# Later placement of the final layer-norm work within each pipelined step, with matching reordering of the Vector and Pool tails

A Trainium2 kernel in raw Bass, reviewed for correctness before it was run.

## The reference

~~~python
import numpy as np
import jax
import jax.numpy as jnp
def _softmax(x, axis=-1):
    return jax.nn.softmax(x, axis=axis)
def _gelu(x):
    return jax.nn.gelu(x, approximate=True)
def _silu(x):
    return jax.nn.silu(x)
def _sigmoid(x):
    return jax.nn.sigmoid(x)
def _layernorm(x, axis=-1, eps=1e-05):
    m = jnp.mean(x, axis=axis, keepdims=True)
    v = jnp.var(x, axis=axis, keepdims=True)
    return (x - m) / jnp.sqrt(v + eps)
def _scatter_add(tgt, idx, src, axis=0):
    return tgt.at[idx].add(src)
def _segment_sum(src, seg, n):
    return jax.ops.segment_sum(src, seg, n)
kernel_name = 'mk_adj_resnorm_d2_adj_r2_dcb7cd'
def setup_inputs(seed: int=0):
    np.random.seed(seed)
    _w = jnp.asarray
    def _rec_inputs():
        import jax
        import jax.numpy as jnp
        _gk = jax.random.key(seed)
        x = 7.22e-05 + 1 * jax.random.normal(jax.random.fold_in(_gk, 1), (64, 128, 256), jnp.float32)
        _w = (1.0 + jnp.arange(128, dtype=jnp.float32)) ** (-0.5)
        _w = _w / _w.mean()
        _pij = jnp.clip(0.0625 * _w[:, None] * _w[None, :], 0.0, 1.0)
        _a = jax.random.uniform(jax.random.fold_in(_gk, 2), (64, 128, 128)) < _pij
        _a = jnp.logical_or(_a, jnp.eye(128, dtype=bool))
        _af = _a.astype(jnp.float32)
        _af = _af * jax.random.uniform(jax.random.fold_in(_gk, 3), (64, 128, 128), jnp.float32, 0.05, 1)
        adj = _af
        _nm = jnp.ones((64, 128), dtype=bool)
        nodemask = jnp.where(_nm, 1.0, 0.0).astype(jnp.float32)
        return (x, adj, nodemask)
    x, adj, nodemask = _rec_inputs()
    def _L0_gnn_setup():
        import jax, jax.numpy as jnp
        import numpy as np
        B, N, IN_DIM, ATT_DIM = (2, 4096, 256, 256)
        key = jax.random.key(seed)
        k1, k2, k3, k4 = jax.random.split(key, 4)
        X = jax.random.normal(k1, (B, N, IN_DIM), dtype=jnp.float32)
        adj = jax.random.uniform(k2, (B, N, N), dtype=jnp.float32)
        mask = jnp.ones((B, N), dtype=jnp.float32)
        Wqk = jax.random.normal(k3, (IN_DIM, 2 * ATT_DIM), dtype=jnp.float32) / np.sqrt(IN_DIM)
        Wv = jax.random.normal(k4, (IN_DIM, IN_DIM), dtype=jnp.float32) / np.sqrt(IN_DIM)
        return {'X': X, 'adj': adj, 'mask': mask, 'Wqk': Wqk, 'Wv': Wv}
    _L0_gnn_all = _L0_gnn_setup()
    _L0_gnn_in = {k: v for k, v in _L0_gnn_all.items() if k in ('Wqk', 'Wv')}
    del _L0_gnn_all
    def _L1_gnn_setup():
        import jax, jax.numpy as jnp
        import numpy as np
        EPS_LN = 1e-05
        def hypergraph_conv(x, adj, W, b):
            N, C, _ = adj.shape
            H = (adj != 0).astype(x.dtype)
            w = adj.reshape(N, -1)[:, :C]
            xw = jnp.einsum('ncd,hd->nch', x, W)
            Dn = jnp.einsum('nce,ne->nc', H, w)
            Dn = jnp.where(Dn > 0, 1.0 / Dn, 0.0)
            Be = H.sum(axis=1)
            Be = jnp.where(Be > 0, 1.0 / Be, 0.0)
            m = Be[:, :, None] * jnp.einsum('nce,nch->neh', H, xw)
            out = Dn[:, :, None] * jnp.einsum('nce,neh->nch', H, m)
            return out + b
        def layer_norm(x, g, b):
            mu = jnp.mean(x, axis=-1, keepdims=True)
            var = jnp.var(x, axis=-1, keepdims=True)
            return (x - mu) * jax.lax.rsqrt(var + EPS_LN) * g + b
        key = jax.random.key(seed)
        ks = jax.random.split(key, 4)
        N, C, Din, Dh, Dout = (16, 512, 256, 512, 256)
        x = jax.random.normal(ks[0], (N, C, Din), dtype=jnp.float32)
        adj = jax.random.uniform(ks[1], (N, C, C), dtype=jnp.float32, minval=0.1, maxval=1.0)
        W1 = jax.random.normal(ks[2], (Dh, Din), dtype=jnp.float32) * (1.0 / np.sqrt(Din))
        b1 = jnp.zeros((Dh,), dtype=jnp.float32)
        gamma = jnp.ones((Dh,), dtype=jnp.float32)
        beta = jnp.zeros((Dh,), dtype=jnp.float32)
        W2 = jax.random.normal(ks[3], (Dout, Dh), dtype=jnp.float32) * (1.0 / np.sqrt(Dh))
        b2 = jnp.zeros((Dout,), dtype=jnp.float32)
        return {'x': x, 'adj': adj, 'W1': W1, 'b1': b1, 'gamma': gamma, 'beta': beta, 'W2': W2, 'b2': b2}
    _L1_gnn_all = _L1_gnn_setup()
    _L1_gnn_in = {k: v for k, v in _L1_gnn_all.items() if k in ('W1', 'b1', 'gamma', 'beta', 'W2', 'b2')}
    del _L1_gnn_all
    return {'x': x, 'adj': adj, 'nodemask': nodemask, 'L0_gnn_Wqk': _L0_gnn_in['Wqk'], 'L0_gnn_Wv': _L0_gnn_in['Wv'], 'L1_gnn_W1': _L1_gnn_in['W1'], 'L1_gnn_b1': _L1_gnn_in['b1'], 'L1_gnn_gamma': _L1_gnn_in['gamma'], 'L1_gnn_beta': _L1_gnn_in['beta'], 'L1_gnn_W2': _L1_gnn_in['W2'], 'L1_gnn_b2': _L1_gnn_in['b2']}
def reference(x, adj, nodemask, L0_gnn_Wqk, L0_gnn_Wv, L1_gnn_W1, L1_gnn_b1, L1_gnn_gamma, L1_gnn_beta, L1_gnn_W2, L1_gnn_b2):
    import jax
    import jax.numpy as jnp
    def _L0_gnn_ref(X, adj, mask, Wqk, Wv):
        import jax, jax.numpy as jnp
        import numpy as np
        B, N, IN_DIM, ATT_DIM = (2, 4096, 256, 256)
        qk = X @ Wqk
        q, k = jnp.split(qk, 2, axis=-1)
        v = X @ Wv
        att_dim = q.shape[-1]
        inv_scale = 1.0 / jnp.sqrt(jnp.float32(att_dim))
        k_m = k * mask[:, :, None]
        agg = jnp.einsum('bij,bjd->bid', adj, k_m)
        w = inv_scale * mask * jnp.einsum('bid,bid->bi', q, agg)
        L = jax.nn.softmax(w, axis=1)[:, :, None] * v
        return L
    def _L1_gnn_ref(x, adj, W1, b1, gamma, beta, W2, b2):
        import jax, jax.numpy as jnp
        import numpy as np
        EPS_LN = 1e-05
        def hypergraph_conv(x, adj, W, b):
            N, C, _ = adj.shape
            H = (adj != 0).astype(x.dtype)
            w = adj.reshape(N, -1)[:, :C]
            xw = jnp.einsum('ncd,hd->nch', x, W)
            Dn = jnp.einsum('nce,ne->nc', H, w)
            Dn = jnp.where(Dn > 0, 1.0 / Dn, 0.0)
            Be = H.sum(axis=1)
            Be = jnp.where(Be > 0, 1.0 / Be, 0.0)
            m = Be[:, :, None] * jnp.einsum('nce,nch->neh', H, xw)
            out = Dn[:, :, None] * jnp.einsum('nce,neh->nch', H, m)
            return out + b
        def layer_norm(x, g, b):
            mu = jnp.mean(x, axis=-1, keepdims=True)
            var = jnp.var(x, axis=-1, keepdims=True)
            return (x - mu) * jax.lax.rsqrt(var + EPS_LN) * g + b
        h = jax.nn.relu(hypergraph_conv(x, adj, W1, b1))
        h = layer_norm(h, gamma, beta)
        y = hypergraph_conv(h, adj, W2, b2)
        return y + x
    x = _layernorm(x + _L0_gnn_ref(x, adj, nodemask, L0_gnn_Wqk, L0_gnn_Wv), axis=-1)
    x = _layernorm(x + _L1_gnn_ref(x, adj, L1_gnn_W1, L1_gnn_b1, L1_gnn_gamma, L1_gnn_beta, L1_gnn_W2, L1_gnn_b2), axis=-1)
    return x
_drawn_inputs = setup_inputs
def setup_inputs(seed=0):
    import zlib
    import numpy as np
    out = dict(_drawn_inputs(seed))
    spreads = {'L1_gnn_b1': (0.0, 0.1),
     'L1_gnn_gamma': (1.0, 0.2),
     'L1_gnn_beta': (0.0, 0.1),
     'L1_gnn_b2': (0.0, 0.1)}
    factors = {}
    for name, (base, spread) in spreads.items():
        noise = np.random.default_rng([zlib.crc32(name.encode()), seed]).standard_normal(out[name].shape)
        drawn = base * np.exp(spread * noise) if base else spread * noise
        out[name] = jnp.asarray(drawn.astype(out[name].dtype))
    for name, factor in factors.items():
        out[name] = (out[name] * factor).astype(out[name].dtype)
    return out
~~~

## The kernel before

This version passed the check below.

Parts that the change does not touch are left out, as marked.

~~~python
from contextlib import ExitStack
import concourse.bass as bass
from concourse import mybir
ALU = mybir.AluOpType
ACT = mybir.ActivationFunctionType
F32 = mybir.dt.float32
F32R = mybir.dt.float32r
BF16 = mybir.dt.bfloat16
AX_X = mybir.AxisListType.X
P = 128
EPS = 1e-5
class Group:
    def __init__(self, it, k):
        self.n = it * 2 + k
        self.half = it + k // 2
        self.par = k % 2
def wait(eng, sem, value):
    if isinstance(value, int) and value <= 0:
        return
    eng.wait_ge(sem, value)
def plain(eng, sem):
    eng.wait_ge(sem, 1)
def build_program(nc, x, adj, nodemask, Wqk, Wv, W1, b1, gamma, beta, W2, b2, out):
    B, N, D = x.shape
    DH = W1.shape[0]
    GR = 4
    NG = B // GR
    DC = D // P
    HC = DH // P
    GN = GR * N
    W2N = D + 2
    ALL = (0, 1, 2, 3)
    HALVES = ((0, 1), (2, 3))
    assert N == P and DC == 2 and HC == 4 and GN == 512 and NG % 2 == 0
    with ExitStack() as ctx:
        def sb(name, shape, dt=F32):
            return ctx.enter_context(nc.sbuf_tensor(name, shape, dt))
        def sem(name):
            return ctx.enter_context(nc.semaphore(name))
# ... lines 40 to 124 left out
        ps = ctx.enter_context(nc.psum_tensor("ps", [P, 8, 512], F32))
# ... lines 126 to 134 left out
        LAST_BANK = (0, 1, 2, 3)
        ps_c2 = ps[:, 6:8, :].rearrange("p a (b d) -> p (a b) d", d=D)
        s = {name: sem(name) for name in """
# ... lines 138 to 146 left out
            hmu2_ready hvar_ready hve_ready rs_ready u0_ready u_ready u_hi_ready u_lo_ready
            base0_ready base_ready f_ready st2_ready mv2_ready ve2_ready rstd2_ready nmr_ready y_ready y2_ready
            """.split()}
        x_loaded = [sem("x_loaded_even"), sem("x_loaded_odd")]
# ... lines 151 to 153 left out
        M_LOADS = 3
        block = ctx.enter_context(nc.Block())
        @block.sync
        def _(sp):
            def load(g):
# ... lines 159 to 163 left out
                sp.dma_start(mrow_in[:, g.par], nodemask[rows]).then_inc(m_loaded[g.par], 16)
            def load_over(old, new):
                wait(sp, s["mv1_ready"], old.n + 1)
                wait(sp, s["am_ready"], old.n + 1)
                load(new)
            def store(g):
# ... lines 170 to 203 left out
        def _(pe):
# ... lines 205 to 260 left out
            def transpose_inputs(m):
                pe.wait_ge(x_loaded[m.par], 16 * (m.half + 1))
                wait(pe, s["r1_ready"], m.n * GR)
                for c in range(DC):
                    for k in range(GR):
# ... lines 266 to 268 left out
            def transpose_incidence(m):
                pe.wait_ge(s["hn_ready"], m.n + 1)
                wait(pe, s["rr_ready"], m.n)
                wait(pe, s["ssq_ready"], m.n - 1)
                for k in range(GR):
                    mm = nc.tensor.transpose(ps_ht[:, k, :], hn[:, k, :], ident_bf[:])
# ... lines 275 to 284 left out
            def s_product(n):
                pe.wait_ge(s["tt_ready"], n.n + 1)
                pe.wait_ge(s["xt_ready"], n.n * DC + DC)
                wait(pe, s["u0_ready"], n.n * GR - GR)
                for k in range(GR):
                    for c in range(DC):
# ... lines 291 to 319 left out
            def z_product(g):
                pe.wait_ge(s["gp_ready"], g.n + 1)
                wait(pe, s["u0_ready"], g.n * GR - 1)
                for k in range(GR):
                    pe.wait_ge(s["x1_ready"], g.n * GR + k + 1)
# ... lines 325 to 328 left out
            def w1_product(g):
                for hc in range(HC):
                    if hc == 2:
                        wait(pe, s["f_ready"], g.n * GR - GR)
                    for c in range(DC):
                        if hc == 0:
# ... lines 335 to 441 left out
            w2_beta()
            pe.wait_ge(s["cbeta_ready"], 1)
            pe.wait_ge(s["w2c_ready"], 1)
            step(Group(0, 0), Group(0, 1), Group(0, 2), None)
            step(Group(0, 1), Group(0, 2), Group(0, 3), Group(0, 0))
            with pe.Fori(1, NG // 2 - 1) as it:
                for k in range(2):
                    step(Group(it, k), Group(it, k + 1), Group(it, k + 2), Group(it - 1, k + 1))
            step(Group(0, NG - 2), Group(0, NG - 1), None, Group(0, NG - 3))
            end = Group(0, NG - 1)
            z_product(end)
            w1_product(end)
            c2_last(Group(0, NG - 2), ALL, end)
            w2_last(end)
            for ks in HALVES:
                c2_last(end, ks)
        @block.scalar
        def _(act):
            def zt_high(g):
                act.wait_ge(s["z_done"], g.n + 1)
                for c in range(DC):
                    nc.scalar.copy(zt_hi[:, c, :], ps_zt[:, c, :]).then_inc(s["zt_hi_ready"], 1)
            def t_copy(n):
                act.wait_ge(s["t_done"], n.n + 1)
                nc.scalar.copy(tt[:], ps_xt).then_inc(s["tt_ready"], 1)
            def hidden(g, by_block=False):
                for hc in range(HC):
                    act.wait_ge(s["w1_done"], g.n * HC + hc + 1)
                    if hc == 0:
                        wait(act, s["h_lo0_ready"], g.n)
                    if hc == 1:
                        wait(act, s["h_lo_ready"], g.n * (HC - 1))
                    nc.scalar.activation(h[:, hc, :], ps[:, W1_BANK[hc], :], ACT.Relu,
                                         bias=vec_cols[:, hc:hc + 1]).then_inc(s["h_ready"], 1)
                    act.wait_ge(s["h_ready"], g.n * HC + hc + 1)
                    nc.scalar.copy(h_hi[:, hc, :], h[:, hc, :]).then_inc(s["h_hi_ready"], 1)
                    if by_block:
                        if hc == 0:
                            act.wait_ge(s["q1_ready"], g.n)
                        nc.scalar.activation(sq[:, hc, :], h[:, hc, :], ACT.Square).then_inc(s["sq_ready"], 1)
                if not by_block:
                    wait(act, s["q1_ready"], g.n)
                    nc.scalar.activation(sq[:], h[:], ACT.Square).then_inc(s["sq_ready"], HC)
            def final_norm(g, ks=ALL):
                act.wait_ge(s["nmr_ready"], g.n * GR + ks[-1] + 1)
                if ks[0] == 0:
                    wait(act, stored[g.par], 16 * g.half)
                for k in ks:
                    nc.scalar.activation(y[:, g.par, k, :], f[:, k, :], ACT.Identity, bias=nmr[:, k:k + 1],
                                         scale=rstd2[:, k:k + 1]).then_inc(s["y_ready"], 1)
            def softmax_exp(n):
                act.wait_ge(s["wbias_ready"], n.n + 1)
                nc.scalar.activation(e_row[:], w_row[:], ACT.Exp, bias=w_bias[:], scale=1.0 / 16.0,
                                     accum_out=e_sum[:]).then_inc(s["e_ready"], 1)
            def u_copy(g, ks=ALL, bank=W2_BANK):
                for k in ks:
                    act.wait_ge(s["w2_done"], g.n * GR + k + 1)
                    if k == 0:
                        wait(act, s["u_ready"], g.n * GR)
                    nc.scalar.copy(u0[:, k, :], ps[:, bank[k], 0:W2N]).then_inc(s["u0_ready"], 1)
            def u_high(g):
                act.wait_ge(s["u_ready"], g.n * GR + GR)
                wait(act, s["c2_done"], g.n * GR)
                nc.scalar.copy(u_hi[:], u[:]).then_inc(s["u_hi_ready"], 1)
            def g_copy(n):
                act.wait_ge(s["g_done"], n.n + 1)
                wait(act, s["c2_done"], n.n * GR - GR)
                nc.scalar.copy(gp[:, n.par], ps_s).then_inc(s["gp_ready"], 1)
            def g_high(n):
                act.wait_ge(s["gp_ready"], n.n + 1)
                nc.scalar.copy(gp_hi[:, n.par], gp[:, n.par]).then_inc(s["gp_hi_ready"], 1)
            def xt_copy(m, parts=("xt", "high")):
                if "xt" in parts:
                    for c in range(DC):
                        act.wait_ge(s["xt_done"], m.n * DC + c + 1)
                        nc.scalar.copy(xt[:, c, :], ps_xt[:, c, :]).then_inc(s["xt_ready"], 1)
                if "high" in parts:
                    for c in range(DC):
                        act.wait_ge(s["xt_ready"], m.n * DC + c + 1)
                        nc.scalar.copy(xt_hi[:, c, :], xt[:, c, :]).then_inc(s["xt_hi_ready"], 1)
            def step(g, n, m, last, old):
                zt_high(g)
                t_copy(n)
                if last:
                    u_high(last)
                hidden(g)
                softmax_exp(n)
                if old:
                    final_norm(old)
                u_copy(g, (0,))
                g_copy(n)
                g_high(n)
                u_copy(g, (1, 2))
                if m:
                    xt_copy(m)
                u_copy(g, (3,))
            def w2_scaled():
                act.wait_ge(s["w2_tr"], 1)
                nc.scalar.copy(w2_t, ps[:, 6:8, :].rearrange("p a (b d) -> p (a b) d", d=D)).then_inc(
                    s["w2t_ready"], 1)
                act.wait_ge(s["vec_ready"], 1)
                for hc in range(HC):
                    off = (hc % 2) * D
                    ins = nc.scalar.activation(w2_g[:, hc, :], ps[:, 6 + hc // 2, off:off + D], ACT.Copy,
                                               scale=vec_cols[:, HC + hc:HC + hc + 1])
                ins.then_inc(s["w2g_ready"], 1)
            act.dma_start(wqk_raw[:], Wqk.rearrange("(c p) a -> p c a", p=P)).then_inc(s["wqk_loaded"], 16)
            act.dma_start(wv_raw[:], Wv.rearrange("(c p) a -> p c a", p=P)).then_inc(s["wv_loaded"], 16)
            first = Group(0, 0)
            xt_copy(first, ("xt",))
            act.wait_ge(s["wqk_tr"], 1)
            nc.scalar.copy(wq_t, ps[:, 4, :].rearrange("p (a d) -> p a d", a=DC)).then_inc(s["wqk_copied"], 1)
            xt_copy(first, ("high",))
            act.wait_ge(s["m_done"], 1)
            nc.scalar.copy(m_hi[:], ps[:, 6, :].rearrange("p (a d) -> p a d", a=DC)).then_inc(s["m_hi_ready"], 1)
            act.wait_ge(s["wv_loaded"], 16)
            nc.scalar.copy(wv_hi[:], wv_raw[:]).then_inc(s["wv_hi_ready"], 1)
            act.wait_ge(s["w1_tr"], 1)
            nc.scalar.copy(w1_hi[:], ps[:, 4:6, :]).then_inc(s["w1_hi_ready"], 1)
            t_copy(first)
            w2_scaled()
            softmax_exp(first)
            g_copy(first)
            g_high(first)
            xt_copy(Group(0, 1))
            act.wait_ge(s["w2beta_done"], 1)
            nc.scalar.copy(cbeta[:], ps[:, 5, 0:D]).then_inc(s["cbeta_ready"], 1)
            act.wait_ge(s["consts_ready"], 1)
            act.wait_ge(s["w2c_ready"], 1)
            nc.scalar.copy(w2_hi[:, :, 0:D], w2_c[:]).then_inc(s["w2_hi_ready"], 1)
            step(Group(0, 0), Group(0, 1), Group(0, 2), None, None)
            step(Group(0, 1), Group(0, 2), Group(0, 3), Group(0, 0), None)
            with act.Fori(1, NG // 2 - 1) as it:
                for k in range(2):
                    step(Group(it, k), Group(it, k + 1), Group(it, k + 2), Group(it - 1, k + 1), Group(it - 1, k))
            step(Group(0, NG - 2), Group(0, NG - 1), None, Group(0, NG - 3), Group(0, NG - 4))
            end = Group(0, NG - 1)
            zt_high(end)
            hidden(end, by_block=True)
            final_norm(Group(0, NG - 3))
            u_copy(end, ALL, LAST_BANK)
            final_norm(Group(0, NG - 2))
            final_norm(end, HALVES[0])
        @block.vector
        def _(dve):
            V = nc.vector
            def w1_low():
                dve.wait_ge(s["w1_hi_ready"], 1)
                V.tensor_tensor(w1_lo[:], ps[:, 4:6, :], w1_hi[:].bitcast(F32), ALU.subtract).then_inc(
                    s["w1_lo_ready"], 1)
            def w2_centred():
                dve.wait_ge(s["w2mean_done"], 1)
                dve.wait_ge(s["w2g_ready"], 1)
                V.tensor_tensor(w2_c[:], w2_g, ps[:, 4, 0:D].unsqueeze(1).to_broadcast([P, HC, D]),
                                ALU.subtract).then_inc(s["w2c_ready"], 1)
            def xt_low(m):
                for c in range(DC):
                    dve.wait_ge(s["xt_hi_ready"], m.n * DC + c + 1)
                    V.tensor_tensor(xt_lo[:, c, :], xt[:, c, :], xt_hi[:, c, :].bitcast(F32),
                                    ALU.subtract).then_inc(s["xt_lo_ready"], 1)
            def final_sum(g, ks=ALL):
                part = slice(ks[0], ks[-1] + 1)
                done = g.n * GR + ks[-1] + 1
                dve.wait_ge(s["c2_done"], done)
                dve.wait_ge(s["base_ready"], g.n + 1)
                if ks[0] == 0:
                    wait(dve, s["y_ready"], g.n * GR)
                V.tensor_tensor(f[:, part], ps_c2[:, part], base[:, part], ALU.add).then_inc(s["f_ready"], len(ks))
            def final_stats(g, ks=ALL):
                part = slice(ks[0], ks[-1] + 1)
                done = g.n * GR + ks[-1] + 1
                dve.wait_ge(s["f_ready"], done)
                for k in ks:
                    ins = V.bn_stats(st2[:, k, :], f[:, k, :])
                ins.then_inc(s["st2_ready"], len(ks))
                plain(dve, s["vec_ready"])
                dve.wait_ge(s["st2_ready"], done)
                for k in ks:
                    ins = V.bn_aggr(mv2[:, k, :], st2[:, k, :])
                ins.then_inc(s["mv2_ready"], len(ks))
                dve.wait_ge(s["mv2_ready"], done)
                V.tensor_scalar(ve2[:, part], mv2[:, part, 1], EPS, None, ALU.add).then_inc(s["ve2_ready"], len(ks))
            def final_bias(g, ks=ALL):
                part = slice(ks[0], ks[-1] + 1)
                dve.wait_ge(s["rstd2_ready"], g.n * GR + ks[-1] + 1)
# ... lines 627 to 633 left out
            def incidence(m):
                dve.wait_ge(a_loaded[m.par], 16 * (m.half + 1))
                wait(dve, s["pn_ready"], m.n)
                wait(dve, s["ht_done"], m.n)
                V.tensor_scalar(hn[:], a_in[:, m.par], 0.0, None, ALU.not_equal).then_inc(s["hn_ready"], 1)
            def edge_sizes(n):
                dve.wait_ge(s["ht_done"], n.n + 1)
                wait(dve, s["g_done"], n.n)
                V.tensor_copy(ht[:], ps_ht).then_inc(s["ht_ready"], 1)
                dve.wait_ge(s["ht_ready"], n.n + 1)
# ... lines 644 to 659 left out
            def hidden_low(g, hc):
                dve.wait_ge(s["h_hi_ready"], g.n * HC + hc + 1)
                V.tensor_tensor(h_lo[:, hc, :], h[:, hc, :], h_hi[:, hc, :].bitcast(F32),
                                ALU.subtract).then_inc(s["h_lo_ready"], 1)
            def dots(n):
                dve.wait_ge(s["am_ready"], n.n + 1)
                dve.wait_ge(s["s_done"], n.n + 1)
                for k in range(GR):
                    V.tensor_tensor_reduce(dot_junk[:, k, :], ps_s[:, k, :], am[:, k, :], 1.0, 0.0, ALU.mult, ALU.add,
                                           w_col[:, k:k + 1]).then_inc(s["w_ready"], 1)
            def r_scale(n):
                dve.wait_ge(s["pt_done"], n.n + 1)
                dve.wait_ge(s["be_ready"], n.n + 1)
                V.tensor_tensor(rr[:], ps_pt, be[:].unsqueeze(2).to_broadcast([P, GR, N]),
                                ALU.mult).then_inc(s["rr_ready"], 1)
            def softmax_max(n):
                dve.wait_ge(s["wt_done"], n.n + 1)
                V.tensor_tensor(w_row[:], ps[0:GR, 2, 0:N], mrow_in[:, n.par], ALU.mult).then_inc(s["wrow_ready"], 1)
                dve.wait_ge(s["wrow_ready"], n.n + 1)
                V.tensor_reduce(w_max[:], w_row[:], AX_X, ALU.max).then_inc(s["wmax_ready"], 1)
                dve.wait_ge(s["wmax_ready"], n.n + 1)
                V.tensor_scalar(w_bias[:], w_max[:], -1.0 / 16.0, None, ALU.mult).then_inc(s["wbias_ready"], 1)
            def softmax_scale(n):
                dve.wait_ge(s["e_ready"], n.n + 1)
                V.reciprocal(e_inv[:], e_sum[:]).then_inc(s["einv_ready"], 1)
                dve.wait_ge(s["einv_ready"], n.n + 1)
                V.tensor_scalar(p_row[:], e_row[:], e_inv[:], None, ALU.mult).then_inc(s["prow_ready"], 1)
            def residual(n):
                dve.wait_ge(s["pcol_done"], n.n + 1)
                V.tensor_copy(p_col[:], ps[:, 2, N:N + GR]).then_inc(s["pcol_ready"], 1)
                dve.wait_ge(s["pcol_ready"], n.n + 1)
                for k in range(GR):
                    dve.wait_ge(s["v_done"], n.n * GR + k + 1)
                    V.scalar_tensor_tensor(out=r1[:, k, :], in0=ps_v[:, k, :], scalar=p_col[:, k:k + 1],
                                           in1=x_in[:, n.par, k, :], op0=ALU.mult,
                                           op1=ALU.add).then_inc(s["r1_ready"], 1)
            def x1_stats(n):
                for k in range(GR):
                    dve.wait_ge(s["r1_ready"], n.n * GR + k + 1)
                    V.bn_stats(st1[:, k, :], r1[:, k, :]).then_inc(s["st1_ready"], 1)
            def x1_aggregate(n):
                plain(dve, s["vec_ready"])
                dve.wait_ge(s["st1_ready"], n.n * GR + GR)
                for k in range(GR):
                    ins = V.bn_aggr(mv1[:, k, :], st1[:, k, :])
                ins.then_inc(s["mv1_ready"], 1)
                dve.wait_ge(s["mv1_ready"], n.n + 1)
                V.tensor_scalar(ve1[:], mv1[:, :, 1], EPS, None, ALU.add).then_inc(s["ve1_ready"], 1)
            def x1_apply(n):
                dve.wait_ge(s["rstd1_ready"], n.n + 1)
                wait(dve, s["base_ready"], n.n - 1)
                for k in range(GR):
                    V.tensor_scalar(x1[:, n.par, k, :], r1[:, k, :], mv1[:, k, 0:1], rstd1[:, k:k + 1],
                                    ALU.subtract, ALU.mult).then_inc(s["x1_ready"], 1)
            def square_sums(g, q_t):
                dve.wait_ge(s["qt_done"], g.n + 1)
                V.tensor_reduce(ssq[:], q_t, AX_X, ALU.add).then_inc(s["ssq_ready"], 1)
            def square_blocks(g, half):
                dve.wait_ge(s["sq_ready"], g.n * HC + 2 * half + 2)
                V.tensor_tensor(q1[:, half, :], sq[:, 2 * half, :], sq[:, 2 * half + 1, :], ALU.add).then_inc(
                    s["q1_ready"], 1)
                if half == 1:
                    dve.wait_ge(s["q1_ready"], g.n + 2)
                    V.tensor_tensor(q[:], q1[:, 0, :], q1[:, 1, :], ALU.add).then_inc(s["q_ready"], 1)
            def hidden_stats(g, ks=ALL):
                part = slice(ks[0], ks[-1] + 1)
                done = g.n * GR + ks[-1] + 1
                dve.wait_ge(s["u0_ready"], done)
                V.scalar_tensor_tensor(out=hmu2[:, part], in0=u0[:, part, D], scalar=-1.0, in1=u0[:, part, D],
                                       op0=ALU.mult, op1=ALU.mult).then_inc(s["hmu2_ready"], len(ks))
                dve.wait_ge(s["hmu2_ready"], done)
                V.scalar_tensor_tensor(out=hvar[:, part], in0=ssq[:, part], scalar=1.0 / DH, in1=hmu2[:, part],
                                       op0=ALU.mult, op1=ALU.add).then_inc(s["hvar_ready"], len(ks))
                dve.wait_ge(s["hvar_ready"], done)
                V.tensor_scalar(hve[:, part], hvar[:, part], 0.0, EPS, ALU.max, ALU.add).then_inc(
                    s["hve_ready"], len(ks))
            def u_rows(g, ks=ALL, before=None):
                dve.wait_ge(s["rs_ready"], g.n * GR + ks[-1] + 1)
                if before:
                    dve.wait_ge(s["c2_done"], before.n * GR + GR)
                elif ks[0] == 0:
                    wait(dve, s["u_lo_ready"], g.n)
                for k in ks:
                    V.scalar_tensor_tensor(out=u[:, k, :], in0=u0[:, k, 0:D], scalar=rs[:, k:k + 1], in1=cbeta[:],
                                           op0=ALU.mult, op1=ALU.add).then_inc(s["u_ready"], 1)
            def step(g, n, m, last, old):
                zt_low(g)
                if old:
                    final_sum(old)
                if last:
                    u_rows(last)
                degrees(n)
                edge_sizes(n)
                if old:
                    final_stats(old)
                hidden_low(g, 1)
                hidden_low(g, 2)
                dots(n)
                softmax_max(n)
                hidden_low(g, 3)
                r_scale(n)
                if old:
                    final_bias(old)
                softmax_scale(n)
                if m:
                    incidence(m)
                residual(n)
                x1_stats(n)
                x1_aggregate(n)
                x1_apply(n)
                if m:
                    xt_low(m)
                square_sums(g, ps_qt)
                hidden_stats(g)
            first = Group(0, 0)
            dve.wait_ge(s["wqk_tr"], 2)
            V.tensor_copy(wk_t, ps[:, 5, :].rearrange("p (a d) -> p a d", a=DC)).then_inc(s["wqk_copied"], 1)
            incidence(first)
            xt_low(first)
            edge_sizes(first)
            dve.wait_ge(s["m_hi_ready"], 1)
            V.tensor_tensor(m_lo[:], ps[:, 6, :].rearrange("p (a d) -> p a d", a=DC), m_hi[:].bitcast(F32),
                            ALU.subtract).then_inc(s["m_lo_ready"], 1)
            dve.wait_ge(s["vec_tr"], 1)
            V.tensor_copy(vec_cols[:], ps[:, 7, 0:3 * HC]).then_inc(s["vec_ready"], 1)
            degrees(first)
            w1_low()
            dots(first)
            softmax_max(first)
            r_scale(first)
            softmax_scale(first)
            incidence(Group(0, 1))
            residual(first)
            x1_stats(first)
            x1_aggregate(first)
            w2_centred()
            x1_apply(first)
            xt_low(Group(0, 1))
            dve.wait_ge(s["cbeta_ready"], 1)
            step(Group(0, 0), Group(0, 1), Group(0, 2), None, None)
            step(Group(0, 1), Group(0, 2), Group(0, 3), Group(0, 0), None)
            with dve.Fori(1, NG // 2 - 1) as it:
                for k in range(2):
                    step(Group(it, k), Group(it, k + 1), Group(it, k + 2), Group(it - 1, k + 1), Group(it - 1, k))
            step(Group(0, NG - 2), Group(0, NG - 1), None, Group(0, NG - 3), Group(0, NG - 4))
            end = Group(0, NG - 1)
            zt_low(end)
            final_sum(Group(0, NG - 3))
            u_rows(Group(0, NG - 2))
            final_stats(Group(0, NG - 3))
            hidden_low(end, 1)
            final_bias(Group(0, NG - 3))
            square_blocks(end, 0)
            hidden_low(end, 2)
            final_sum(Group(0, NG - 2))
            hidden_low(end, 3)
            square_blocks(end, 1)
            final_stats(Group(0, NG - 2))
            square_sums(end, ps[:, 4, :].rearrange("p (g n) -> p g n", g=GR))
            for ks in HALVES:
                hidden_stats(end, ks)
            final_bias(Group(0, NG - 2))
            for ks in HALVES:
                u_rows(end, ks, Group(0, NG - 2))
            for ks in HALVES:
                final_sum(end, ks)
                final_stats(end, ks)
            final_bias(end, HALVES[0])
            dve.wait_ge(s["rstd2_ready"], end.n * GR + GR)
            dve.wait_ge(stored[end.par], 16 * end.half)
            for k in HALVES[1]:
                V.tensor_scalar(y[:, end.par, k, :], f[:, k, :], mv2[:, k, 0:1], rstd2[:, k:k + 1], ALU.subtract,
                                ALU.mult).then_inc(s["y2_ready"], 1)
        @block.gpsimd
        def _(pool):
            Q = nc.gpsimd
            def setup():
                Q.memset(ident[:], 0.0).then_inc(s["ident_zero"], 1)
                pool.wait_ge(s["ident_zero"], 1)
                Q.affine_select(out=ident[:], in_=ident[:], compare_op=ALU.not_equal, fill=1.0, base=0,
                                pattern=[[-1, P]], channel_multiplier=1).then_inc(s["ident_ready"], 1)
                pool.wait_ge(s["ident_ready"], 1)
                Q.memset(ones[:], 1.0)
                Q.memset(neg_half[:], -0.5)
                Q.tensor_copy(ident_bf[:], ident[:]).then_inc(s["ones_ready"], 1)
                Q.memset(w2_hi[:, :, D:W2N].bitcast(F32), 1.0 / DH)
                Q.memset(w2_lo[:, :, D:W2N].bitcast(F32), 0.0)
                Q.memset(ones_mean[:], 1.0 / DH).then_inc(s["consts_ready"], 1)
            def weight_parts():
                pool.wait_ge(s["wv_hi_ready"], 1)
                Q.tensor_tensor(wv_lo[:], wv_raw[:], wv_hi[:].bitcast(F32), ALU.subtract).then_inc(s["wv_lo_ready"], 1)
                pool.wait_ge(s["vec_ready"], 1)
                Q.tensor_tensor(beta_rows, vec_cols[:, 2 * HC:3 * HC].unsqueeze(2).to_broadcast([P, HC, P]),
                                ones[:].unsqueeze(1).to_broadcast([P, HC, P]), ALU.mult).then_inc(s["beta_ready"], 1)
            def w2_low():
                pool.wait_ge(s["w2_hi_ready"], 1)
                Q.tensor_tensor(w2_lo[:, :, 0:D], w2_c[:], w2_hi[:, :, 0:D].bitcast(F32),
                                ALU.subtract).then_inc(s["w2_lo_ready"], 1)
            def masked_adj(n):
                pool.wait_ge(m_loaded[n.par], 16 * M_LOADS * (n.half + 1))
                wait(pool, s["w_ready"], n.n * GR)
                Q.tensor_tensor(am[:], a_in[:, n.par], mask_in[:, n.par], ALU.mult).then_inc(s["am_ready"], 1)
            def base_rows_0(g):
                pool.wait_ge(s["x1_ready"], g.n * GR + GR)
                Q.tensor_tensor(base0[:], x1[:, g.par], b2_rows[:].unsqueeze(1).to_broadcast([P, GR, D]),
                                ALU.add).then_inc(s["base0_ready"], 1)
            def base_rows(g):
                pool.wait_ge(s["base0_ready"], g.n + 1)
                wait(pool, s["f_ready"], g.n * GR)
                Q.tensor_tensor(base[:], base0[:], x1[:, g.par], ALU.add).then_inc(s["base_ready"], 1)
            def final_rstd(g, ks=ALL):
                part = slice(ks[0], ks[-1] + 1)
                pool.wait_ge(s["ve2_ready"], g.n * GR + ks[-1] + 1)
                if ks[0] == 0:
                    wait(pool, s["y_ready"], g.n * GR)
                Q.tensor_tensor(rstd2[:, part], ve2[:, part], neg_half[:, part], ALU.pow).then_inc(
                    s["rstd2_ready"], len(ks))
            def edge_weights(n):
                pool.wait_ge(m_loaded[n.par], 16 * M_LOADS * (n.half + 1))
                pool.wait_ge(s["hn_ready"], n.n + 1)
                wait(pool, s["deg_ready"], n.n)
                Q.tensor_tensor(he[:], hn[:], edge_in[:, n.par], ALU.mult).then_inc(s["he_ready"], 1)
            def scaled_incidence(n):
                pool.wait_ge(s["dn_ready"], n.n + 1)
                wait(pool, s["pt_done"], n.n)
                Q.tensor_tensor(pn[:], hn[:], dn[:].unsqueeze(2).to_broadcast([P, GR, N]),
                                ALU.mult).then_inc(s["pn_ready"], 1)
            def square_blocks(g):
                pool.wait_ge(s["sq_ready"], g.n * HC + HC)
                Q.tensor_tensor(q1[:], sq[:, 0:2, :], sq[:, 2:4, :], ALU.add).then_inc(s["q1_ready"], 1)
                pool.wait_ge(s["q1_ready"], g.n + 1)
                wait(pool, s["qt_done"], g.n)
                Q.tensor_tensor(q[:], q1[:, 0, :], q1[:, 1, :], ALU.add).then_inc(s["q_ready"], 1)
            def hidden_low_0(g):
                pool.wait_ge(s["h_hi_ready"], g.n * HC + 1)
                Q.tensor_tensor(h_lo[:, 0, :], h[:, 0, :], h_hi[:, 0, :].bitcast(F32),
                                ALU.subtract).then_inc(s["h_lo0_ready"], 1)
            def u_low(g):
                pool.wait_ge(s["u_hi_ready"], g.n + 1)
                Q.tensor_tensor(u_lo[:], u[:], u_hi[:].bitcast(F32), ALU.subtract).then_inc(s["u_lo_ready"], 1)
            def g_low(n):
                pool.wait_ge(s["gp_hi_ready"], n.n + 1)
                Q.tensor_tensor(gp_lo[:, n.par], gp[:, n.par], gp_hi[:, n.par].bitcast(F32),
                                ALU.subtract).then_inc(s["gp_lo_ready"], 1)
            def hidden_rstd(g, ks=ALL):
                part = slice(ks[0], ks[-1] + 1)
                pool.wait_ge(s["hve_ready"], g.n * GR + ks[-1] + 1)
                if ks[0] == 0:
                    wait(pool, s["u_ready"], g.n * GR)
                Q.tensor_tensor(rs[:, part], hve[:, part], neg_half[:, part], ALU.pow).then_inc(
                    s["rs_ready"], len(ks))
            def x1_rstd(n):
                pool.wait_ge(s["ve1_ready"], n.n + 1)
                Q.tensor_tensor(rstd1[:], ve1[:], neg_half[:], ALU.pow).then_inc(s["rstd1_ready"], 1)
            def step(g, n, last, old):
                edge_weights(n)
                masked_adj(n)
                if last:
                    u_low(last)
                scaled_incidence(n)
                hidden_low_0(g)
                if old:
                    final_rstd(old)
                if last:
                    base_rows_0(last)
                    base_rows(last)
                square_blocks(g)
                x1_rstd(n)
                g_low(n)
                hidden_rstd(g)
            setup()
            first = Group(0, 0)
            edge_weights(first)
            weight_parts()
            scaled_incidence(first)
            masked_adj(first)
            x1_rstd(first)
            g_low(first)
            w2_low()
            pool.wait_ge(s["b2_loaded"], 16)
            step(Group(0, 0), Group(0, 1), None, None)
            step(Group(0, 1), Group(0, 2), Group(0, 0), None)
            with pool.Fori(1, NG // 2 - 1) as it:
                for k in range(2):
                    step(Group(it, k), Group(it, k + 1), Group(it - 1, k + 1), Group(it - 1, k))
            step(Group(0, NG - 2), Group(0, NG - 1), Group(0, NG - 3), Group(0, NG - 4))
            end = Group(0, NG - 1)
            hidden_low_0(end)
            final_rstd(Group(0, NG - 3))
            base_rows_0(Group(0, NG - 2))
            base_rows(Group(0, NG - 2))
            final_rstd(Group(0, NG - 2))
            base_rows_0(end)
            for ks in HALVES:
                hidden_rstd(end, ks)
            base_rows(end)
            for ks in HALVES:
                final_rstd(end, ks)
_INS = ['x', 'adj', 'nodemask', 'L0_gnn_Wqk', 'L0_gnn_Wv', 'L1_gnn_W1', 'L1_gnn_b1', 'L1_gnn_gamma', 'L1_gnn_beta',
        'L1_gnn_W2', 'L1_gnn_b2']
def kernel(**inputs):
    import numpy as _np
    import concourse.bacc as _bacc
    from concourse import mybir as _mybir
    from concourse.bass_utils import run_bass_kernel_spmd as _run
    nc = _bacc.Bacc("TRN2", target_bir_lowering=False, num_devices=1)
    arrays, args = {}, []
    for name in _INS:
        a = _np.ascontiguousarray(inputs[name])
        arrays[f"in_{name}"] = a
        args.append(nc.dram_tensor(f"in_{name}", a.shape, _mybir.dt.from_np(a.dtype), kind="ExternalInput").ap())
    shape = inputs['x'].shape
    args.append(nc.dram_tensor("out_x", shape, _mybir.dt.float32, kind="ExternalOutput").ap())
    build_program(nc, *args)
    r = _run(nc, [arrays], core_ids=[0])
    return r.results[0]["out_x"]
~~~

## The change

The final layer norm of the group two steps back is not urgent, so its statistics, reciprocal root, bias and application move towards the end of each step on Vector, Pool and Scalar. The hidden-layer, softmax and residual work of the newer groups can then issue sooner. `dots(n)` moves up by one `hidden_low`, and in the tail `final_sum` of the next-to-last group and the `base` rows are rearranged to shorten the last chain. `base_rows_0` gains a wait on `base_ready` so that `base0` stays protected without the earlier `final_rstd`.

~~~diff
--- before.py
+++ after.py
@@ -525,17 +525,17 @@
                 if last:
                     u_high(last)
                 hidden(g)
                 softmax_exp(n)
-                if old:
-                    final_norm(old)
                 u_copy(g, (0,))
                 g_copy(n)
                 g_high(n)
                 u_copy(g, (1, 2))
                 if m:
                     xt_copy(m)
                 u_copy(g, (3,))
+                if old:
+                    final_norm(old)
             def w2_scaled():
                 act.wait_ge(s["w2_tr"], 1)
                 nc.scalar.copy(w2_t, ps[:, 6:8, :].rearrange("p a (b d) -> p (a b) d", d=D)).then_inc(
                     s["w2t_ready"], 1)
@@ -749,25 +749,25 @@
                 if last:
                     u_rows(last)
                 degrees(n)
                 edge_sizes(n)
-                if old:
-                    final_stats(old)
                 hidden_low(g, 1)
+                dots(n)
                 hidden_low(g, 2)
-                dots(n)
                 softmax_max(n)
                 hidden_low(g, 3)
                 r_scale(n)
-                if old:
-                    final_bias(old)
                 softmax_scale(n)
                 if m:
                     incidence(m)
                 residual(n)
                 x1_stats(n)
                 x1_aggregate(n)
+                if old:
+                    final_stats(old)
                 x1_apply(n)
+                if old:
+                    final_bias(old)
                 if m:
                     xt_low(m)
                 square_sums(g, ps_qt)
                 hidden_stats(g)
@@ -810,11 +810,11 @@
             hidden_low(end, 1)
             final_bias(Group(0, NG - 3))
             square_blocks(end, 0)
             hidden_low(end, 2)
-            final_sum(Group(0, NG - 2))
             hidden_low(end, 3)
             square_blocks(end, 1)
+            final_sum(Group(0, NG - 2))
             final_stats(Group(0, NG - 2))
             square_sums(end, ps[:, 4, :].rearrange("p (g n) -> p g n", g=GR))
             for ks in HALVES:
                 hidden_stats(end, ks)
@@ -860,8 +860,9 @@
                 wait(pool, s["w_ready"], n.n * GR)
                 Q.tensor_tensor(am[:], a_in[:, n.par], mask_in[:, n.par], ALU.mult).then_inc(s["am_ready"], 1)
             def base_rows_0(g):
                 pool.wait_ge(s["x1_ready"], g.n * GR + GR)
+                wait(pool, s["base_ready"], g.n)
                 Q.tensor_tensor(base0[:], x1[:, g.par], b2_rows[:].unsqueeze(1).to_broadcast([P, GR, D]),
                                 ALU.add).then_inc(s["base0_ready"], 1)
             def base_rows(g):
                 pool.wait_ge(s["base0_ready"], g.n + 1)
@@ -917,15 +918,15 @@
                 if last:
                     u_low(last)
                 scaled_incidence(n)
                 hidden_low_0(g)
-                if old:
-                    final_rstd(old)
                 if last:
                     base_rows_0(last)
                     base_rows(last)
                 square_blocks(g)
                 x1_rstd(n)
+                if old:
+                    final_rstd(old)
                 g_low(n)
                 hidden_rstd(g)
             setup()
             first = Group(0, 0)
@@ -943,17 +944,17 @@
                 for k in range(2):
                     step(Group(it, k), Group(it, k + 1), Group(it - 1, k + 1), Group(it - 1, k))
             step(Group(0, NG - 2), Group(0, NG - 1), Group(0, NG - 3), Group(0, NG - 4))
             end = Group(0, NG - 1)
+            base_rows_0(Group(0, NG - 2))
             hidden_low_0(end)
+            base_rows(Group(0, NG - 2))
             final_rstd(Group(0, NG - 3))
-            base_rows_0(Group(0, NG - 2))
-            base_rows(Group(0, NG - 2))
+            base_rows_0(end)
+            base_rows(end)
             final_rstd(Group(0, NG - 2))
-            base_rows_0(end)
             for ks in HALVES:
                 hidden_rstd(end, ks)
-            base_rows(end)
             for ks in HALVES:
                 final_rstd(end, ks)
 _INS = ['x', 'adj', 'nodemask', 'L0_gnn_Wqk', 'L0_gnn_Wv', 'L1_gnn_W1', 'L1_gnn_b1', 'L1_gnn_gamma', 'L1_gnn_beta',
         'L1_gnn_W2', 'L1_gnn_b2']
~~~

## The check

The check is the build for the chip, then a run in the instruction-level simulator with its race detector on. The run must end, and the outputs must be finite and agree with the reference within bounds. The ways it can end:

A. it passes
B. a data race: two accesses to the same memory (SBUF, PSUM or DRAM) that nothing orders, a PSUM bank conflict among them
C. a semaphore race: a wait that different increments can meet, or an increment or clear that is not ordered with a wait and can change what the wait sees
D. deadlock or hang: instructions wait on each other for ever, whether the build finds the cycle, the simulator stops, or the run times out
E. NaN or inf turns up in an output or on the way
F. wrong values: finite, but they differ from the reference by more than the check allows
G. a read of memory that was never written or still holds another tile's data, or an access out of bounds
H. the build refuses the kernel: no space, an operand or instruction that the hardware rules do not allow, or a check of the builder such as low-precision accumulation
I. the chip stops the program with an error

## The review, before the run

Notation: in step g, n = g+1, m = g+2, last = g-1 and old = g-2. NG is 16.

**Cycle in the steady step.** Vector now runs `x1_aggregate(n)`, `final_stats(old)`, `x1_apply(n)`, `final_bias(old)`. Pool runs `x1_rstd(n)`, then `final_rstd(old)`. The handshakes ve1, rstd1, ve2 and rstd2 each point forward in both programs. Scalar's `final_norm(old)` then waits for `nmr_ready`. Nothing ahead of `final_bias` needs a Scalar instruction behind `final_norm`. `xt_low(m)` needs `xt_copy(m)`, which now precedes it.

**y_ready one step later.** `final_sum(g-2)` in step g waits for `y_ready >= (g-2)*4`, which is `final_norm(g-3)` at the end of Scalar step g-1. That needs `u_copy(g-1,(3,))`, hence w2 of g-1. The tensor engine's `f_ready` wait in `w1_product(g)` comes later. No cycle.

**f, nmr, rstd2, mv2, ve2 reuse.**
- `f` is rewritten after `wait(dve, s["y_ready"], g.n * GR)`.
- `rstd2` is rewritten after the same kind of wait on Pool.
- `nmr` follows through `rstd2_ready`.
- `mv2` is safe because y_ready implies the previous `final_bias` finished.
- `ve2` is safe because the previous `final_bias` waited for rstd2.

**base0 on Pool.** Previously `final_rstd(old)` waited for ve2, which implied `final_sum(old)` and so the read of `base0` by `base_rows(old)`. That implication is gone in the step. The new `wait(pool, s["base_ready"], g.n)` replaces it: group g needs groups 0..g-1 done. Group 0 skips the wait, and the first loop trip waits for 1, already on its way.

**Other Pool buffers that might have leaned on final_rstd.**
- `q1`: `hidden_rstd(g-1)` waits for hve, which follows `qt_done` and so the earlier read of `q1`.
- `base` has `f_ready`, `rs` has `u_ready`, `pn` has `pt_done`, `he` has `deg_ready`.

**Scalar buffers after the removed mid-step wait.** `u0` has `u_ready`. `gp` has `c2_done`. `xt` is ordered through `xt_done`, which follows `r1_ready`. `h` has the h_lo waits, and `x1_rstd` after `square_blocks` covers the read by `Square`.

**x1.** `x1_apply(n)` waits for `base_ready >= n-1`, covering `base_rows(g-1)`, which last reads that parity.

**Tail.** `base_rows(15)` needs `f_ready >= 60`, from `final_sum(14)`. That needs `base_ready >= 15` (`base_rows(14)`, earlier on Pool), `c2_done(14)`, and `y_ready >= 56` from `final_norm(13)`. `final_norm(13)` needs `final_rstd(13)`, also earlier on Pool. Only afterwards come `final_rstd(14)` and `hidden_rstd(15)`. This closes.

**PSUM.** Only `dots` and the tail's `final_sum(14)` move among PSUM readers. `dots` keeps its `s_done` wait. `final_sum(14)` reads banks 6 and 7. The last c2 product needs `u` of group 15, whose `u_rows` sit after that sum and its f_ready wait in Vector order. `w2_last` uses banks 0 to 4.

**dots before hidden_low(g, 2).** This hangs only if the scores of n wait for low parts of g. `s_product` waits for `tt`, `xt` and `u0` of g-1, not for `h_lo`.

**Counts, numerics, shapes.** No increment was added or removed. Arithmetic and shapes are unchanged.

**Least trusted place.** The sync engine's loop is not shown. `final_bias(g-2)` now follows `incidence(m)`, which waits for `a_loaded` of g+2. If sync issued `store(g-2)` before `load_over(g, g+2)`, the store would wait for a norm that waits for that load, and the run would hang. The old order tolerated either arrangement. Load first is the natural order: `mv1_ready` and `am_ready` of g arrive in step g-1, ahead of y of g-2. A second, smaller doubt is a hidden alias of a scratch buffer such as `dot_junk`.

Chances: A 0.74, B 0.09, C 0.02, D 0.11, E 0.01, F 0.01, G 0.01, H 0.01, I 0.00.

Forecast: A

## The result

The version passed the check.

## An earlier try

An earlier version of this change failed with a data race:

~~~text
RaceCondition: Single-core race (core 0)
WRITE(base0) without proper synchronization with prior op READ(base0) which is Pool instruction #214, but this WRITE is only synchronized with Pool instructions through #212.
Prior Instruction I-3068 :  PL TensorTensor wait:S[f_ready]>=56 out=[dt.float32@base_set:[[1024, 128], [1, 1024]]] in=[dt.float32@base0_set:[[1024, 128], [1, 1024]], dt.float32@x1_set:[[2048, 128], [1, 1024]]] op=AluOpType.add  update:S[base_ready]++1
Current Instruction I-3073 :  PL TensorTensor wait:S[x1_ready]>=64 out=[dt.float32@base0_set:[[1024, 128], [1, 1024]]] in=[dt.float32@x1_set+1024:[[2048, 128], [1, 1024]], dt.float32@b2_rows_set:[[256, 128], [0, 4], [1, 256]]] op=AluOpType.add  update:S[base0_ready]++1
~~~

From that version to this one:

~~~diff
--- before.py
+++ after.py
@@ -855,18 +855,19 @@
                 pool.wait_ge(s["w2_hi_ready"], 1)
                 Q.tensor_tensor(w2_lo[:, :, 0:D], w2_c[:], w2_hi[:, :, 0:D].bitcast(F32),
                                 ALU.subtract).then_inc(s["w2_lo_ready"], 1)
             def masked_adj(n):
                 pool.wait_ge(m_loaded[n.par], 16 * M_LOADS * (n.half + 1))
                 wait(pool, s["w_ready"], n.n * GR)
                 Q.tensor_tensor(am[:], a_in[:, n.par], mask_in[:, n.par], ALU.mult).then_inc(s["am_ready"], 1)
             def base_rows_0(g):
                 pool.wait_ge(s["x1_ready"], g.n * GR + GR)
+                wait(pool, s["base_ready"], g.n)
                 Q.tensor_tensor(base0[:], x1[:, g.par], b2_rows[:].unsqueeze(1).to_broadcast([P, GR, D]),
                                 ALU.add).then_inc(s["base0_ready"], 1)
             def base_rows(g):
                 pool.wait_ge(s["base0_ready"], g.n + 1)
                 wait(pool, s["f_ready"], g.n * GR)
                 Q.tensor_tensor(base[:], base0[:], x1[:, g.par], ALU.add).then_inc(s["base_ready"], 1)
             def final_rstd(g, ks=ALL):
                 part = slice(ks[0], ks[-1] + 1)
                 pool.wait_ge(s["ve2_ready"], g.n * GR + ks[-1] + 1)
~~~

## Which parts matter

Each of these was run through the same check:

- the change without its part at lines 529 to 530 (from `if old:`) of the kernel before: failed with a data race ("RaceCondition: Single-core race (core 0) / WRITE(y) without proper synchronization with prior op READ(y) that updates stored_even to 16, but this WRITE only waited on stored_even >= 0. The prior op is SDMA packets on HWDGE queue of SP (qSPDynamicHW) engines 0,1,2,3,4,5,6,7,8,9,10,11,12,13,14,15 (#31 on engine 0). / Prior Instruction I-128 :  SP DMACopy out=[dt.float32@out_x_set:R[SP_tmp_126][[256, 128], [32768, 4], [1, 256]], R64[SP_bcreg1_lo:SP_bcreg1_hi]] in=[dt.float32@y_set:[[2048, 128], [256, 4], [1, 256]], R64[SP_bcreg1_lo:SP_bcreg1_hi]] queue=qSPD")
- the change without its part at lines 538 to 757 (from `def w2_scaled():`) of the kernel before: failed with a data race ("RaceCondition: Single-core race (core 0) / READ(st2) without proper synchronization with prior op WRITE(st2) which is DVE instruction #216, but this READ is only synchronized with DVE instructions through #214. / Prior Instruction I-2391 : DVE BNStats wait:S[f_ready]>=R[DVE_tmp_2260] out=[dt.float32@st2_set:[[24, 128], [1, 6]]] in=[dt.float32@f_set:[[1024, 128], [1, 256]]] ")
- the change without its part at lines 864 to 922 (from `Q.tensor_tensor(base0[:], x1[:, g.par], b2_rows[:].unsqueeze(1).to_bro`) of the kernel before: failed with a data race ("RaceCondition: Single-core race (core 0) / READ(rstd2) without proper synchronization with prior op WRITE(rstd2) which is Pool instruction #54, but this READ is only synchronized with Pool instructions through #53. / Prior Instruction I-2971 :  PL TensorTensor out=[dt.float32@rstd2_set:[[4, 128], [1, 4]]] in=[dt.float32@ve2_set:[[4, 128], [1, 4]], dt.float32@neg_half_set:[[4, 128], [1, 4]]] op=AluOpType.pow  update:S[rstd2_ready]+=4")

## Why

The change moves the final norm of group g-2 later in step g. It holds because every needed order that the early placement gave is either given again by another wait or stated anew.

**base0.** `base_rows(g-1)` reads it and `base_rows_0(g)` overwrites it, both on Pool. Before the change, a `final_rstd` always stood between them. Its `ve2_ready` wait implies `final_sum` of that group, which waits on `base_ready`.

In the steps, the order survives without the new line. `base_rows_0(last)` comes after `u_low(last)`, which waits for `u_hi_ready`, hence `u_ready`, hence `u_rows(last)` on Vector. That follows `final_sum(old)` and its `dve.wait_ge(s["base_ready"], g.n + 1)`. For the tail's `base_rows_0(Group(0, NG - 2))`, the preceding `hidden_rstd(14)` follows `x1_apply(15)`, whose wait asks for `base_ready` 14.

The tail's `base_rows_0(end)` has no such path. The old tail ran `final_rstd(Group(0, NG - 2))` before it; the new tail runs only `final_rstd(Group(0, NG - 3))`. That covers `base_rows` through group 13. Its own `x1_ready` wait of 64 follows `x1_apply(15)`, again only `base_ready` 14.

The earlier try decides this. Its reader waits `S[f_ready]>=56` (14 × 4, so `base_rows` of group 14), and its writer waits `S[x1_ready]>=64` (15 × 4 + 4, so `base_rows_0` of group 15). The two-instruction gap, #212 to #214, fits `base_rows_0`, `hidden_low_0`, `base_rows` in the new tail. The version with `wait(pool, s["base_ready"], g.n)` added asks for 15 there and passes. The wait cannot hang in itself, since `base_rows(g-1)` precedes it in Pool order.

**f, nmr, rstd2, mv2, ve2.** `wait(dve, s["y_ready"], g.n * GR)` in `final_sum` and `wait(pool, s["y_ready"], g.n * GR)` in `final_rstd` hold off the next group until the norm has read its inputs. The later `final_norm` only makes these waits resolve later.

**Move on all three engines.** Vector issues `ve2`, Pool answers with `rstd2`, Vector issues `nmr`, Scalar reads it. The new positions keep this order: `x1_rstd(n)` before `final_rstd(old)` on Pool matches `x1_aggregate(n)` before `final_stats(old)` on Vector. `xt_copy(m)` now precedes `final_norm(old)`, so `xt_low(m)` does not depend on the norm.

**Tail.** `base_rows(end)` waits for `f_ready` 60, from `final_sum(14)`. That sum needs `base_ready` 15 and `y_ready` 56. Both rest on `base_rows(14)` and `final_rstd(13)`, which come earlier on Pool.

**Runs with a part left out.** Each leaves at least one half of a move undone.
- Without lines 529 to 530, `final_norm(old)` runs twice per step. Nothing orders the second copy's write of `y` after the store's read.
- Without lines 538 to 757, `final_stats(old)` runs twice and the step has no `final_norm`. The `st2_ready` count is met by the first copy while the second writes `st2`.
- Without lines 864 to 922, `final_rstd(old)` runs twice, and `rstd2` is read while the other copy's write is not ordered.

These show that the counting semaphores do not tolerate a repeated producer. They do not test the new positions one by one. The third also drops the `base_ready` wait, but it fails on `rstd2` first, so only the earlier try speaks for that wait.

The evidence does not settle whether moving `dots(n)` or the tail's `final_sum` is needed, nor whether the version is faster. A version with the wait only in the tail was not run.

## On a chip

Nothing shown reports a chip run or a time, so any gain is open. The Trainium skill's GPSIMD Engine Reference says each Pool core works through its own 16 partitions. Whether the unordered overwrite of `base0` in the earlier try would ever show as wrong data on silicon is therefore also open.

## The review in hindsight

The forecast was right, and the deciding step was checking what `final_rstd(old)` had implied for `base0` and finding the new `wait(pool, s["base_ready"], g.n)` in its place.

One gap is the location. The review says "That implication is gone in the step." That is true of the path through `final_rstd(old)`, but in the step `u_low(last)` still carries the same order through `u_rows(last)` and `final_sum(old)`. The place that had lost it was the tail, at `base_rows_0(end)`, as the earlier try's 56 and 64 show. The review's tail paragraph traced deadlock only and did not revisit `base0` there. Listing the Pool tail line by line would have shown it: after `base_rows` of group 14, only `final_rstd` of group 13 stands before the overwrite. Since the new wait sits inside the function, it covers both places and the conclusion stood.

The named least trusted place, sync load and store order, was a fair doubt about lines left out; the pass closes it.

## What to carry to other kernels

When an instruction moves, list the orders its waits gave to later instructions on the same engine, then look for another path in the loop body and, separately, in the prologue and tail. Here the body kept a path and the tail did not. Two compute instructions on one engine, Vector, Scalar or Pool, that touch the same memory, at least one of them writing it, still need a stated order: the race detector refused the unguarded Pool overwrite, and the Trainium skill's page VectorE: DVE Perf Modes reports stale same-engine reads without a semaphore. With counting semaphores, a producer that runs twice meets its readers' waits early, so both halves of a move must land together.
